# A change to a kernel

A Trainium2 kernel in Tile for eight cores. Each change is traced through the code before it is run; then its result is given, and at the end why.

## The reference

~~~python
import numpy as np
import jax
import jax.numpy as jnp
def _softmax(x, axis=-1):
    return jax.nn.softmax(x, axis=axis)
def _gelu(x):
    return jax.nn.gelu(x, approximate=True)
def _silu(x):
    return jax.nn.silu(x)
def _sigmoid(x):
    return jax.nn.sigmoid(x)
def _layernorm(x, axis=-1, eps=1e-05):
    m = jnp.mean(x, axis=axis, keepdims=True)
    v = jnp.var(x, axis=axis, keepdims=True)
    return (x - m) / jnp.sqrt(v + eps)
def _scatter_add(tgt, idx, src, axis=0):
    return tgt.at[idx].add(src)
def _segment_sum(src, seg, n):
    return jax.ops.segment_sum(src, seg, n)
kernel_name = 'mk_rec_standalone_d1_rec_r8_d2cd60'
def setup_float32(seed: int=0):
    np.random.seed(seed)
    _w = jnp.asarray
    def _rec_inputs():
        import jax
        import jax.numpy as jnp
        _rk = jax.random.key(0)
        r_inputs = -7.10856e-05 + 0.999911 * jax.random.normal(jax.random.fold_in(_rk, 1), (2048, 128, 128), jnp.float32)
        return r_inputs
    r_inputs = _rec_inputs()
    def _L0_rec_setup():
        import jax, jax.numpy as jnp
        import numpy as np
        BS, F, E = (512, 128, 128)
        A, NH = (128, 2)
        key = jax.random.key(0)
        ks = jax.random.split(key, 12)
        s = 0.02
        return {'inputs': jax.random.normal(ks[0], (BS, F, E), dtype=jnp.float32), 'unary_w': jax.random.normal(ks[1], (NH, E), dtype=jnp.float32) * s, 'unary_b': jax.random.normal(ks[2], (NH,), dtype=jnp.float32) * s, 'wq_w': jax.random.normal(ks[3], (A, E), dtype=jnp.float32) * s, 'wq_b': jax.random.normal(ks[4], (A,), dtype=jnp.float32) * s, 'wk_w': jax.random.normal(ks[5], (A, E), dtype=jnp.float32) * s, 'wk_b': jax.random.normal(ks[6], (A,), dtype=jnp.float32) * s, 'wv_w': jax.random.normal(ks[7], (A, E), dtype=jnp.float32) * s, 'wv_b': jax.random.normal(ks[8], (A,), dtype=jnp.float32) * s, 'res_w': jax.random.normal(ks[9], (E, E), dtype=jnp.float32) * s, 'res_b': jax.random.normal(ks[10], (E,), dtype=jnp.float32) * s}
    _L0_rec_all = _L0_rec_setup()
    _L0_rec_in = {k: v for k, v in _L0_rec_all.items() if k in ('unary_w', 'unary_b', 'wq_w', 'wq_b', 'wk_w', 'wk_b', 'wv_w', 'wv_b', 'res_w', 'res_b')}
    del _L0_rec_all
    return {'r_inputs': r_inputs, 'L0_rec_unary_w': _L0_rec_in['unary_w'], 'L0_rec_unary_b': _L0_rec_in['unary_b'], 'L0_rec_wq_w': _L0_rec_in['wq_w'], 'L0_rec_wq_b': _L0_rec_in['wq_b'], 'L0_rec_wk_w': _L0_rec_in['wk_w'], 'L0_rec_wk_b': _L0_rec_in['wk_b'], 'L0_rec_wv_w': _L0_rec_in['wv_w'], 'L0_rec_wv_b': _L0_rec_in['wv_b'], 'L0_rec_res_w': _L0_rec_in['res_w'], 'L0_rec_res_b': _L0_rec_in['res_b']}
def reference_float32(r_inputs, L0_rec_unary_w, L0_rec_unary_b, L0_rec_wq_w, L0_rec_wq_b, L0_rec_wk_w, L0_rec_wk_b, L0_rec_wv_w, L0_rec_wv_b, L0_rec_res_w, L0_rec_res_b):
    import jax
    import jax.numpy as jnp
    def _L0_rec_ref(inputs, unary_w, unary_b, wq_w, wq_b, wk_w, wk_b, wv_w, wv_b, res_w, res_b):
        import jax, jax.numpy as jnp
        import numpy as np
        BS, F, E = (512, 128, 128)
        A, NH = (128, 2)
        bs = inputs.shape[0]
        n_head = unary_w.shape[0]
        attn_dim = wq_w.shape[0]
        dph = attn_dim // n_head
        unary = inputs @ unary_w.T + unary_b
        unary_weight = jax.nn.softmax(unary, axis=1).reshape(bs * n_head, -1, 1)
        query = (inputs @ wq_w.T + wq_b).reshape(bs * n_head, -1, dph)
        key = (inputs @ wk_w.T + wk_b).reshape(bs * n_head, -1, dph)
        value = (inputs @ wv_w.T + wv_b).reshape(bs * n_head, -1, dph)
        mu_query = query - query.mean(axis=1, keepdims=True)
        mu_key = key - key.mean(axis=1, keepdims=True)
        pair_weight = jnp.einsum('bnd,bmd->bnm', mu_query, mu_key) / jnp.sqrt(jnp.asarray(dph, dtype=inputs.dtype))
        pair_weight = jax.nn.softmax(pair_weight, axis=2)
        attn = unary_weight + pair_weight
        output = (attn @ value).reshape(bs, -1, attn_dim)
        output = output + inputs @ res_w.T + res_b
        return output
    y = _L0_rec_ref(r_inputs, L0_rec_unary_w, L0_rec_unary_b, L0_rec_wq_w, L0_rec_wq_b, L0_rec_wk_w, L0_rec_wk_b, L0_rec_wv_w, L0_rec_wv_b, L0_rec_res_w, L0_rec_res_b)
    return y
_drawn_inputs = setup_float32
def setup_float32(seed=0):
    import zlib
    import numpy as np
    out = dict(_drawn_inputs(seed))
    spreads = {}
    factors = {'L0_rec_unary_b': 200.0,
     'L0_rec_wq_w': 8.0,
     'L0_rec_wq_b': 8.0,
     'L0_rec_wk_w': 8.0,
     'L0_rec_wk_b': 8.0}
    for name, (base, spread) in spreads.items():
        noise = np.random.default_rng([zlib.crc32(name.encode()), seed]).standard_normal(out[name].shape)
        drawn = base * np.exp(spread * noise) if base else spread * noise
        out[name] = jnp.asarray(drawn.astype(out[name].dtype))
    for name, factor in factors.items():
        out[name] = (out[name] * factor).astype(out[name].dtype)
    return out
def setup_inputs():
    return {k: jnp.asarray(v).astype(jnp.bfloat16) for k, v in setup_float32(0).items()}
def reference(**inputs):
    out = reference_float32(**{k: v.astype(jnp.float32) for k, v in inputs.items()})
    return jax.tree.map(lambda v: v.astype(jnp.bfloat16), out)
~~~

## The kernel

This version passes the check below.

~~~python
from concourse import mybir
from concourse.libnrt import logical_to_physical_core_id, PhysicalAddress
from concourse.kernels.custom_comms.operand import get_peer_info
BF = mybir.dt.bfloat16
F32 = mybir.dt.float32
AF = mybir.ActivationFunctionType
ALU = mybir.AluOpType
AX = mybir.AxisListType
R = 32
NB = 7
CH = 1024
NG = 32
def input_shard_spec():
    return {"r_inputs": (("core_a", "core_b", "hbm"), None, None)}
def _pa(arm, rank):
    base = arm.logical - arm.logical % 8
    return PhysicalAddress.from_phys(
        logical_to_physical_core_id(base + rank, arm.node_id_4, trn_type="TRN2"), node_id=arm.node_id_4)
def kernel(tc, ins, outs):
    nc = tc.nc
    PE, DV, AC, PO = nc.tensor, nc.vector, nc.scalar, nc.gpsimd
    out = outs[0]
    x = ins["r_inputs"]
    outv = out[:, :, :].rearrange("(c r h) f e -> r c h (f e)", c=8, r=R)
    xv = x[:, :, :].flatten().rearrange("(c p f) -> p c f", p=128, f=256)
    pid = nc.sync.partition_id()
    is0 = (pid == 0)
    from contextlib import ExitStack
    with ExitStack() as es:
        P1 = es.enter_context(tc.sbuf_pool(name="const", bufs=1))
        XP = es.enter_context(tc.sbuf_pool(name="xp", bufs=6))
        TP = es.enter_context(tc.sbuf_pool(name="tp", bufs=7))
        WP = es.enter_context(tc.sbuf_pool(name="wp", bufs=2))
        MP = es.enter_context(tc.sbuf_pool(name="mp", bufs=3))
        SP = es.enter_context(tc.sbuf_pool(name="sp", bufs=4))
        PQ = es.enter_context(tc.psum_pool(name="pq", bufs=2))
        PS = es.enter_context(tc.psum_pool(name="pst", bufs=2))
        PV = es.enter_context(tc.psum_pool(name="pv", bufs=1))
        PM = es.enter_context(tc.psum_pool(name="pm", bufs=2))
        xt_in = {}
        def load_x(c):
            t = XP.tile([128, 8, 256], BF, name="x")
            for k in range(2 if c else 4):
                n = 4 if c else 2
                nc.sync.dma_start(out=t[:, k * n:(k + 1) * n, :], in_=xv[:, c * 8 + k * n:c * 8 + (k + 1) * n, :])
            xt_in[c] = t
        wraw = P1.tile([128, 4, 128], BF, name="wraw")
        load_x(0)
        for i, n in enumerate(("L0_rec_wq_w", "L0_rec_wk_w", "L0_rec_wv_w", "L0_rec_res_w")):
            nc.scalar.dma_start(out=wraw[:, i, :], in_=ins[n][:, :])
        uw = P1.tile([2, 128], BF, name="uw")
        nc.scalar.dma_start(out=uw[:], in_=ins["L0_rec_unary_w"][:, :])
        b2 = P1.tile([2, 3, 64], BF, name="b2")
        for i, n in enumerate(("L0_rec_wq_b", "L0_rec_wk_b", "L0_rec_wv_b")):
            nc.scalar.dma_start(out=b2[:, i, :], in_=ins[n][:].rearrange("(j d) -> j d", j=2))
        rb2 = P1.tile([2, 64], BF, name="rb2")
        nc.scalar.dma_start(out=rb2[:], in_=ins["L0_rec_res_b"][:].rearrange("(j d) -> j d", j=2))
        load_x(1)
        idf = P1.tile([128, 128], F32, name="idf")
        PO.memset(idf[:], 0.0)
        PO.affine_select(out=idf[:], in_=idf[:], compare_op=ALU.not_equal, fill=1.0, base=0,
                         pattern=[[-1, 128]], channel_multiplier=1)
        idb = P1.tile([128, 128], BF, name="idb")
        DV.tensor_copy(idb[:], idf[:])
        hm = P1.tile([128, 4], BF, name="hm")
        DV.memset(hm[:], 0.0)
        for c in range(4):
            DV.memset(hm[32 * c:32 * c + 32, c:c + 1], 1.0 / 64)
        lsel = P1.tile([2, 128], BF, name="lsel")
        DV.tensor_copy(lsel[:].rearrange("p (l m) -> p l m", l=2), idf[0:2, 0:2].unsqueeze(2).to_broadcast([2, 2, 64]))
        jsum = P1.tile([2, 4, 32], BF, name="jsum")
        DV.memset(jsum[:], 64.0)
        DV.memset(jsum[:, :, 24:32], 0.0)
        rsel = P1.tile([2, 4, 32], BF, name="rsel")
        DV.memset(rsel[:], 0.0)
        DV.tensor_scalar(out=rsel[:, :, 24:26], in0=idf[0:2, 0:2].unsqueeze(1).to_broadcast([2, 4, 2]), scalar1=128.0,
                         scalar2=None, op0=ALU.mult)
        c2 = P1.tile([2, 2], BF, name="c2")
        DV.tensor_scalar(out=c2[:], in0=idf[0:2, 0:2], scalar1=-0.5, scalar2=None, op0=ALU.add)
        mpj = P1.tile([128, 4, 2], F32, name="mpj")
        DV.tensor_reduce(out=mpj[:], in_=idf[:].rearrange("p (a k j) -> p a j k", a=4, j=2), axis=AX.X, op=ALU.add)
        m16 = P1.tile([128, 16], F32, name="m16")
        i4 = idf[:].rearrange("p (a k j) -> p k a j", a=4, j=2)
        DV.tensor_reduce(out=m16[:], in_=i4, axis=AX.XY, op=ALU.add)
        mask = P1.tile([128, 3, 2, 2, 64], BF, name="mask")
        m12 = P1.tile([128, 3, 2, 2], F32, name="m12")
        DV.tensor_tensor(out=m12[:].rearrange("p g s h -> p (g s h)"), in0=m16[:, 0:12],
                         in1=m16[:, 12:13].to_broadcast([128, 12]), op=ALU.add)
        m16v = m12[:]
        for g4 in range(3):
            DV.tensor_copy(mask[:, g4], m16v[:, g4].unsqueeze(3).to_broadcast([128, 2, 2, 64]))
        wT = P1.tile([128, 4, 128], BF, name="wT")
        pw = PQ.tile([128, 512], F32, name="pq")
        pwb = pw[:].bitcast(BF)
        for i in range(4):
            PE.transpose(pwb[:, i * 128:(i + 1) * 128], wraw[:, i, :], idb[:])
        DV.tensor_copy(wT[:].rearrange("p a b -> p (a b)"), pwb[:, 0:512])
        wqT = [wT[:, 0, 0:64], wT[:, 0, 64:128]]
        wkT = [wT[:, 1, 0:64], wT[:, 1, 64:128]]
        wvT = [wT[:, 2, 0:64], wT[:, 2, 64:128]]
        wrT = wT[:, 3, :]
        wqa = P1.tile([128, 64], BF, name="wqa")
        t64 = P1.tile([128, 64], F32, name="t64")
        DV.tensor_tensor(out=t64[:], in0=wqT[0], in1=wqT[1], op=ALU.add)
        DV.tensor_scalar(out=wqa[:], in0=t64[:], scalar1=0.5, scalar2=None, op0=ALU.mult)
        wvs = P1.tile([128, 64], BF, name="wvs")
        DV.tensor_tensor(out=t64[:], in0=wvT[0], in1=wvT[1], op=ALU.add)
        DV.tensor_scalar(out=wvs[:], in0=t64[:], scalar1=64.0, scalar2=None, op0=ALU.mult)
        pu = PM.tile([128, 512], F32, name="pm")
        pub = pu[:].bitcast(BF)
        PE.transpose(pub[:, 0:2], uw[:], idb[0:2, 0:2])
        wu = P1.tile([128, 8, 32], BF, name="wu")
        DV.memset(wu[:], 0.0)
        for s in range(8):
            DV.tensor_copy(wu[:, s, 4 * s:4 * s + 4].rearrange("p (h j) -> p h j", h=2),
                           pub[:, 0:2].unsqueeze(1).to_broadcast([128, 2, 2]))
        pb = PQ.tile([128, 512], F32, name="pq")
        brep = b2[:, 0, :].unsqueeze(1).to_broadcast([2, 2, 64])
        bq2 = P1.tile([2, 128], BF, name="bq2")
        DV.tensor_copy(bq2[:].rearrange("p (h d) -> p h d", h=2), b2[:, 0, :].unsqueeze(1).to_broadcast([2, 2, 64]))
        bk2 = P1.tile([2, 128], BF, name="bk2")
        DV.tensor_copy(bk2[:].rearrange("p (h d) -> p h d", h=2), b2[:, 1, :].unsqueeze(1).to_broadcast([2, 2, 64]))
        PE.matmul(pb[:, 0:2], lhsT=bq2[:], rhs=c2[:], start=True, stop=True)
        PE.matmul(pb[:, 2:4], lhsT=bk2[:], rhs=idb[0:2, 0:2], start=True, stop=True)
        PE.matmul(pb[:, 64:128], lhsT=lsel[:], rhs=b2[:, 2, :], start=True, stop=True)
        PE.matmul(pb[:, 128:192], lhsT=jsum[:].rearrange("p a b -> p (a b)"), rhs=b2[:, 2, :], start=True, stop=False)
        PE.matmul(pb[:, 128:192], lhsT=rsel[:].rearrange("p a b -> p (a b)"), rhs=rb2[:], start=False, stop=True)
        bqc = P1.tile([128, 2], F32, name="bqc")
        bk = P1.tile([128, 2], F32, name="bk")
        bv = P1.tile([128, 64], F32, name="bv")
        bvs = P1.tile([128, 64], F32, name="bvs")
        DV.tensor_copy(bqc[:], pb[:, 0:2])
        DV.tensor_copy(bk[:], pb[:, 2:4])
        DV.tensor_copy(bv[:], pb[:, 64:128])
        DV.tensor_copy(bvs[:], pb[:, 128:192])
        vts = []
        for k in range(3):
            v = P1.tile([128, 16, 65], BF, name=f"v{k}")
            DV.memset(v[:, :, 64:65], 1.0)
            vts.append(v)
        slots = [P1.tile([128, 7, CH], BF, name=f"slot{i}") for i in range(NB)]
        cc = es.enter_context(tc.collective(replica_groups=[list(range(8))], shared_outs=[s[:] for s in slots], sems=2 * NB + 1))
        arr, creds, junk = cc.sems[:NB], cc.sems[NB:2 * NB], cc.sems[2 * NB]
        mines = {}
        def exchange(r):
            mine, slot = mines.pop(r), slots[r % NB]
            for arm in tc.SwitchCoreId([mybir.EngineType.Pool], n=128):
                rank = arm.logical % 8
                if rank:
                    pi = get_peer_info(arm.pa, _pa(arm, 0))
                    if r >= NB:
                        cc.wait_inc(creds[r % NB], 1, block_collective=True)
                    cc.remote_dma(slot[:, rank - 1, :], mine[:], remote_sem=arr[r % NB], pid=pi.peer_pid,
                                  routing_id=pi.peer_routing_id, dma_engine_mask=pi.peer_dma_mask)
                else:
                    if r == 0:
                        cc.wait_entry_barrier(synchronizes=[slot[:]])
                    n = 0
                    for q in range(1, 8):
                        s = _pa(arm, q)
                        n += bin(get_peer_info(s, arm.pa).peer_dma_mask).count("1")
                        if r >= NB:
                            pi = get_peer_info(arm.pa, s)
                            m = pi.peer_dma_mask & -pi.peer_dma_mask
                            cc.remote_sem_update(creds[r % NB], pid=pi.peer_pid, routing_id=pi.peer_routing_id,
                                                 dma_engine_mask=m, release=[slot[:]] if q == 1 else [], local_sem=junk)
                    if r == R - 1:
                        cc.wait_inc(junk, 7 * (R - NB), block_collective=True)
                    cc.wait_inc(arr[r % NB], n, acquire=[slot[:]])
            for q in range(8):
                src = mine[:] if q == 0 else slot[:, q - 1, :]
                dst = outv[r, q].flatten().rearrange("(c p f) -> p c f", p=128, f=256)
                nc.sync.dma_start(out=dst, in_=src.rearrange("p (c f) -> p c f", f=256), cond=is0)
        S = {}
        def batch(g):
            return (0, 0) if g == 0 else ((g - 1) // 3 + 1, (g - 1) % 3)
        def groups(b):
            return [0] if b == 0 else [g for g in range(3 * b - 2, 3 * b + 1) if g < NG]
        def pm():
            return PM.tile([128, 512], F32, name="pm")
        def st_T(g):
            if g % 2 == 0 and g // 2 + 2 < NG // 2 and g // 2 + 2 not in xt_in:
                load_x(g // 2 + 2)
            xin = xt_in[g // 2][:, (g % 2) * 4:(g % 2) * 4 + 4, :]
            d = S.setdefault(g, {})
            pt = PM.tile([128, 512], F32, name="pm")
            ptb = pt[:].bitcast(BF)
            for r in range(2):
                for p in range(4):
                    PE.transpose(ptb[:, p * 256 + r * 128:p * 256 + (r + 1) * 128], xin[:, p, r * 128:(r + 1) * 128], idb[:])
            xt = TP.tile([128, 1024], BF, name="xt")
            AC.copy(xt[:].rearrange("p (a c r) -> p a r c", a=4, r=2), ptb.rearrange("p (a r c) -> p a r c", a=4, r=2))
            d["xt"] = xt
        def st_xb(g, small):
            d = S.setdefault(g, {})
            if g % 2 == 0 and g // 2 + 2 < NG // 2 and g // 2 + 2 not in xt_in:
                load_x(g // 2 + 2)
            xin = xt_in[g // 2][:, (g % 2) * 4:(g % 2) * 4 + 4, :]
            px = small[:, 0:16]
            for p in range(4):
                for r in range(2):
                    PE.matmul(px[:, 4 * p:4 * p + 4], lhsT=xin[:, p, r * 128:(r + 1) * 128], rhs=hm[:],
                              start=(r == 0), stop=(r == 1))
            b, k = batch(g)
            if k == 0:
                S["xb", b] = TP.tile([128, 4, 4, 4], BF, name="xb", bufs=3)
                DV.memset(S["xb", b][:, :, len(groups(b)):, :], 0.0)
            xb = S["xb", b]
            AC.copy(xb[:, :, k, :], px.rearrange("p (a c) -> p a c", a=4))
            d["xb"] = xb
        def st_qb(g, small):
            d = S[g]
            pqb = small[:, 0:8]
            for h in range(2):
                PE.matmul(pqb[64 * h:64 * h + 64].rearrange("p (a s) -> p a s", a=4), lhsT=wqa[:],
                          rhs=d["xb"][:, :, batch(g)[1], h::2], start=True, stop=True)
            qb = SP.tile([128, 2, 8], F32, name="qb", bufs=5)
            DV.tensor_tensor(out=qb[:], in0=pqb.unsqueeze(1).to_broadcast([128, 2, 8]),
                             in1=bqc[:].unsqueeze(2).to_broadcast([128, 2, 8]), op=ALU.subtract)
            d["qb"] = qb
        def xhead(d, h):
            return d["xt"][:].rearrange("p (s h f) -> p s h f", h=2, f=64)[:, :, h, :]
        def st_Q(g, j):
            d = S[g]
            if j == 0:
                d["q"] = WP.tile([128, 8, 2, 64], BF, name="q")
            pq = PQ.tile([128, 512], F32, name="pq")
            for h in range(2):
                PE.matmul(pq[64 * h:64 * h + 64, :].rearrange("p (a b) -> p a b", b=64), lhsT=wqT[j], rhs=xhead(d, h),
                          start=True, stop=True)
            DV.tensor_tensor(out=d["q"][:, :, j], in0=pq[:].rearrange("p (s f) -> p s f", s=8),
                             in1=d["qb"][:, j, :].unsqueeze(2).to_broadcast([128, 8, 64]), op=ALU.subtract)
        def st_K(g, l):
            d = S[g]
            if l == 0:
                d["k"] = WP.tile([128, 8, 2, 64], BF, name="k")
            pq = PQ.tile([128, 512], F32, name="pq")
            for h in range(2):
                PE.matmul(pq[64 * h:64 * h + 64, :].rearrange("p (a b) -> p a b", b=64), lhsT=wkT[l], rhs=xhead(d, h),
                          start=True, stop=True)
            AC.activation(d["k"][:, :, l], pq[:].rearrange("p (s f) -> p s f", s=8), AF.Identity, bias=bk[:, l:l + 1])
        def st_V(g, qd):
            d = S[g]
            v = d["v"] = vts[g % 3]
            xt4 = d["xt"][:].rearrange("p (s h f) -> p s h f", s=8, h=2)
            pq = PQ.tile([128, 512], F32, name="pq")
            for s in range(4):
                for h in range(2):
                    c = (s * 2 + h) * 64
                    for l in range(2):
                        PE.matmul(pq[64 * l:64 * l + 64, c:c + 64], lhsT=xt4[:, qd * 4 + s, h], rhs=wvT[l],
                                  start=True, stop=True)
            DV.tensor_tensor(out=v[:, qd * 8:qd * 8 + 8, 0:64], in0=pq[:].rearrange("p (a b) -> p a b", b=64),
                             in1=bv[:].unsqueeze(1).to_broadcast([128, 8, 64]), op=ALU.add)
        def st_E(g, qd):
            d = S[g]
            if qd == 0:
                d["e"] = WP.tile([128, 2, 8, 128], BF, name="e")
            pst = [PS.tile([128, 512], F32, name="ps") for _ in range(2)]
            for s in range(4):
                sm = qd * 4 + s
                for h in range(2):
                    PE.matmul(pst[h][:, s * 128:(s + 1) * 128],
                              lhsT=d["k"][64 * h:64 * h + 64, sm].rearrange("p l f -> p (l f)"),
                              rhs=d["q"][64 * h:64 * h + 64, sm].rearrange("p l f -> p (l f)"),
                              start=True, stop=True)
            for h in range(2):
                AC.activation(d["e"][:, h, qd * 4:qd * 4 + 4, :].rearrange("p s n -> p (s n)"), pst[h][:], AF.Exp, scale=0.125)
        def st_Z(b):
            gs = groups(b)
            pz = pm()[:, 0:128]
            for sub in range(2 * len(gs)):
                for p in range(4):
                    PE.matmul(pz[32 * p:32 * p + 32], lhsT=wu[:, sub, :],
                              rhs=S[gs[sub // 2]]["xt"][:, (2 * p + sub % 2) * 128:(2 * p + sub % 2 + 1) * 128],
                              start=(sub == 0), stop=(sub == 2 * len(gs) - 1))
            nm = SP.tile([128, 1], F32, name="nm")
            DV.tensor_reduce(out=nm[:], in_=pz, axis=AX.X, op=ALU.max, negate=True)
            ue = SP.tile([128, 128], BF, name="ue")
            us = SP.tile([128, 1], F32, name="us")
            AC.activation(ue[:], pz, AF.Exp, bias=nm[:], accum_out=us[:])
            ui = SP.tile([128, 1], F32, name="ui")
            DV.reciprocal(ui[:], us[:])
            ri = SP.tile([128, 8], F32, name="ri")
            PO.tensor_scalar(out=ri[:], in0=mpj[:].rearrange("p a j -> p (a j)"), scalar1=ui[:], scalar2=None, op0=ALU.mult)
            um = WP.tile([128, 3, 2, 128], BF, name="um")
            for g4 in range(len(gs)):
                PO.tensor_tensor(out=um[:, g4], in0=mask[:, g4].rearrange("p s h f -> p s (h f)"),
                                 in1=ue[:].unsqueeze(1).to_broadcast([128, 2, 128]), op=ALU.mult)
            xbe = SP.tile([128, 64, 2], BF, name="xbe")
            PO.tensor_copy(xbe[:], S["xb", b][:].rearrange("p a g c -> p (a g c)").unsqueeze(2).to_broadcast([128, 64, 2]))
            S["u", b] = [um, ri, xbe]
        def st_vs(b, small):
            um, ri, xbe = S["u", b]
            pvs = small[:, 64:128]
            PE.matmul(pvs, lhsT=xbe[:].rearrange("p a b -> p (a b)"), rhs=wvs[:], start=True, stop=True)
            w0 = SP.tile([128, 64], F32, name="w0")
            DV.tensor_tensor(out=w0[:], in0=pvs, in1=bvs[:], op=ALU.add)
            wz = SP.tile([128, 4, 2, 64], BF, name="wz")
            PO.tensor_tensor(out=wz[:].rearrange("p a j d -> p (a j) d"), in0=w0[:].unsqueeze(1).to_broadcast([128, 8, 64]),
                             in1=ri[:].unsqueeze(2).to_broadcast([128, 8, 64]), op=ALU.mult)
            S["u", b] = (um, wz)
        def st_PV(g, hf):
            d = S[g]
            pv = PV.tile([128, 2, 512], F32, name="pv")
            for pp in range(2):
                p = hf * 2 + pp
                for r in range(2):
                    for j in range(2):
                        for c in range(4):
                            s, h = c // 2, c % 2
                            sm = 2 * p + s
                            n0 = j * 64 + r
                            o = (r * 2 + j) * 65
                            PE.matmul(pv[32 * c:32 * c + 32, pp, o:o + 65], lhsT=d["e"][:, h, sm, n0:n0 + 64 - r:2],
                                      rhs=d["v"][:, sm * 2 + h, :], start=True, stop=True, tile_position=(0, 32 * c))
            o4 = pv[:, :, 0:260].rearrange("p q (a b) -> p q a b", b=65)
            ri = SP.tile([128, 2, 4], F32, name="rinv")
            DV.reciprocal(ri[:], o4[:, :, :, 64])
            tmp = d["tmp", hf] = WP.tile([128, 2, 4, 64], BF, name="tmp", bufs=4)
            DV.tensor_tensor(out=tmp[:], in0=o4[:, :, :, 0:64],
                             in1=ri[:].unsqueeze(3).to_broadcast([128, 2, 4, 64]), op=ALU.mult)
        def st_add(g, hf):
            d = S[g]
            if hf == 0:
                mines[g] = MP.tile([128, CH], BF, name="mine")
            PO.tensor_tensor(out=mines[g][:, hf * 512:hf * 512 + 512], in0=d["rs", hf][:],
                             in1=d["tmp", hf][:].rearrange("p q a b -> p (q a b)"), op=ALU.add)
        def st_R(g, hf):
            d = S[g]
            b, g4 = batch(g)
            um, wz = S["u", b]
            pr = PM.tile([128, 512], F32, name="pm")
            p4 = pr[:].rearrange("p (q r a) -> p r q a", q=2, r=2)
            for r in range(2):
                PE.matmul(p4[:, r], lhsT=um[:, g4].rearrange("p s a -> p (s a)")[:, r::2],
                          rhs=wz[:, hf * 2:hf * 2 + 2].rearrange("p q j d -> p q (j d)"), start=(r == 0), stop=False,
                          skip_group_check=True)
            for pp in range(2):
                p = hf * 2 + pp
                for r in range(2):
                    PE.matmul(p4[:, r, pp], lhsT=d["xt"][:, p * 256 + r:(p + 1) * 256:2], rhs=wrT, start=False, stop=True,
                              skip_group_check=True)
            rs = d["rs", hf] = SP.tile([128, 512], BF, name="rs")
            if hf == 0:
                AC.copy(rs[:], pr[:])
            else:
                DV.tensor_copy(rs[:], pr[:])
        st_T(0)
        st_xb(0, pm())
        S["qb"] = [0]
        tdone = 1
        es.enter_context(tc.manual_schedule(engines={mybir.EngineType.PE}))
        vs_todo = None
        for t in range(-1, NG + 1):
            n, b = t + 1, t - 1
            todo = [g for g in range(tdone, NG) if g <= (t + 4 if t > 0 else 2 * t + 3)]
            tdone += len(todo)
            q_ok, e_ok, b_ok = n < NG, 0 <= t < NG, 0 <= b < NG
            for g in S["qb"]:
                st_qb(g, pm())
            S["qb"] = todo
            if q_ok:
                st_Q(n, 0)
                st_K(n, 0)
            if e_ok:
                st_E(t, 0)
            if q_ok:
                st_V(n, 0)
                st_V(n, 1)
            if b_ok:
                st_PV(b, 0)
            if todo or vs_todo is not None:
                small = pm()
                for g in todo:
                    st_xb(g, small)
                    small = pm() if g != todo[-1] else small
                if vs_todo is not None:
                    st_vs(vs_todo, small)
                    vs_todo = None
            if b_ok:
                st_R(b, 0)
                st_add(b, 0)
            for g in todo:
                st_T(g)
            if b_ok:
                st_R(b, 1)
            if q_ok:
                st_Q(n, 1)
                st_K(n, 1)
            if e_ok:
                st_E(t, 1)
            if b_ok:
                st_PV(b, 1)
                st_add(b, 1)
            for bb in range(12):
                if groups(bb) and groups(bb)[-1] < tdone and ("z", bb) not in S:
                    S["z", bb] = 1
                    st_Z(bb)
                    vs_todo = bb
            if b_ok:
                exchange(b)
~~~

## The check

Each version is built for the chip and then run in the instruction-level simulator with its race detector on. The run must end, and the outputs must be finite and agree with the reference within bounds. A version can fail by a data race, a semaphore race, a deadlock, NaN or inf, wrong values, a read of memory that it has not written, or a refusal by the build. The simulator fills memory that was never written with NaN and refuses most reads of bytes that still belong to an earlier tile. Tile gives a tile its slot at its first write; tiles of one tag take their slots in the order in which the code first writes them, while other ready work may be reordered; a deadlock over slots is found when the kernel is built.

## Change 1, to the kernel above

~~~diff
--- before.py
+++ after.py
@@ -1,4 +1,4 @@
-from concourse import mybir
+from concourse import bass, mybir
 from concourse.libnrt import logical_to_physical_core_id, PhysicalAddress
 from concourse.kernels.custom_comms.operand import get_peer_info
 BF = mybir.dt.bfloat16
@@ -6,12 +6,13 @@
 AF = mybir.ActivationFunctionType
 ALU = mybir.AluOpType
 AX = mybir.AxisListType
-R = 32
-NB = 7
+NB = 6
 CH = 1024
-NG = 32
+NG = 33
+NG0 = 256 - 7 * NG
+XB = 16
 def input_shard_spec():
-    return {"r_inputs": (("core_a", "core_b", "hbm"), None, None)}
+    return {}
 def _pa(arm, rank):
     base = arm.logical - arm.logical % 8
     return PhysicalAddress.from_phys(
@@ -21,15 +22,17 @@
     PE, DV, AC, PO = nc.tensor, nc.vector, nc.scalar, nc.gpsimd
     out = outs[0]
     x = ins["r_inputs"]
-    outv = out[:, :, :].rearrange("(c r h) f e -> r c h (f e)", c=8, r=R)
-    xv = x[:, :, :].flatten().rearrange("(c p f) -> p c f", p=128, f=256)
+    outv = out[:, :, :].rearrange("(g h) f e -> g (h f e)", h=8)
+    xg = x[:, :, :].rearrange("(g h) f e -> g (h f e)", h=8)
     pid = nc.sync.partition_id()
     is0 = (pid == 0)
+    not0 = (pid > 0)
+    base = nc.s_assert_within(not0 * (pid * NG - (NG - NG0)), 0, 256 - NG,
+                              skip_runtime_bounds_check_because="pid is in range(8)")
     from contextlib import ExitStack
     with ExitStack() as es:
         P1 = es.enter_context(tc.sbuf_pool(name="const", bufs=1))
-        XP = es.enter_context(tc.sbuf_pool(name="xp", bufs=6))
-        TP = es.enter_context(tc.sbuf_pool(name="tp", bufs=7))
+        TP = es.enter_context(tc.sbuf_pool(name="tp", bufs=6))
         WP = es.enter_context(tc.sbuf_pool(name="wp", bufs=2))
         MP = es.enter_context(tc.sbuf_pool(name="mp", bufs=3))
         SP = es.enter_context(tc.sbuf_pool(name="sp", bufs=4))
@@ -38,14 +41,16 @@
         PV = es.enter_context(tc.psum_pool(name="pv", bufs=1))
         PM = es.enter_context(tc.psum_pool(name="pm", bufs=2))
         xt_in = {}
-        def load_x(c):
-            t = XP.tile([128, 8, 256], BF, name="x")
-            for k in range(2 if c else 4):
-                n = 4 if c else 2
-                nc.sync.dma_start(out=t[:, k * n:(k + 1) * n, :], in_=xv[:, c * 8 + k * n:c * 8 + (k + 1) * n, :])
-            xt_in[c] = t
+        xring = [P1.tile([128, 4, 256], BF, name=f"x{k}") for k in range(XB)]
+        def load_x(g):
+            t = xt_in[g] = xring[g % XB]
+            src = xg[bass.ds(base + g, 1)].flatten().rearrange("(c p f) -> p c f", p=128, f=256)
+            if g == 0:
+                for k in range(2):
+                    nc.sync.dma_start(out=t[:, 2 * k:2 * k + 2], in_=src[:, 2 * k:2 * k + 2])
+            else:
+                nc.sync.dma_start(out=t[:], in_=src, **({} if g < NG0 else {"cond": not0}))
         wraw = P1.tile([128, 4, 128], BF, name="wraw")
-        load_x(0)
         for i, n in enumerate(("L0_rec_wq_w", "L0_rec_wk_w", "L0_rec_wv_w", "L0_rec_res_w")):
             nc.scalar.dma_start(out=wraw[:, i, :], in_=ins[n][:, :])
         uw = P1.tile([2, 128], BF, name="uw")
@@ -55,13 +60,19 @@
             nc.scalar.dma_start(out=b2[:, i, :], in_=ins[n][:].rearrange("(j d) -> j d", j=2))
         rb2 = P1.tile([2, 64], BF, name="rb2")
         nc.scalar.dma_start(out=rb2[:], in_=ins["L0_rec_res_b"][:].rearrange("(j d) -> j d", j=2))
-        load_x(1)
+        for g in range(XB):
+            load_x(g)
         idf = P1.tile([128, 128], F32, name="idf")
         PO.memset(idf[:], 0.0)
         PO.affine_select(out=idf[:], in_=idf[:], compare_op=ALU.not_equal, fill=1.0, base=0,
                          pattern=[[-1, 128]], channel_multiplier=1)
         idb = P1.tile([128, 128], BF, name="idb")
-        DV.tensor_copy(idb[:], idf[:])
+        PO.memset(idb[:], 0.0)
+        PO.affine_select(out=idb[:], in_=idb[:], compare_op=ALU.not_equal, fill=1.0, base=0,
+                         pattern=[[-1, 128]], channel_multiplier=1)
+        warm = P1.tile([1, 1], F32, name="warm")
+        DV.memset(warm[:], 0.0)
+        AC.activation(warm[:], warm[:], AF.Exp)
         hm = P1.tile([128, 4], BF, name="hm")
         DV.memset(hm[:], 0.0)
         for c in range(4):
@@ -164,12 +175,12 @@
                             m = pi.peer_dma_mask & -pi.peer_dma_mask
                             cc.remote_sem_update(creds[r % NB], pid=pi.peer_pid, routing_id=pi.peer_routing_id,
                                                  dma_engine_mask=m, release=[slot[:]] if q == 1 else [], local_sem=junk)
-                    if r == R - 1:
-                        cc.wait_inc(junk, 7 * (R - NB), block_collective=True)
+                    if r == NG - 1:
+                        cc.wait_inc(junk, 7 * (NG - NB), block_collective=True)
                     cc.wait_inc(arr[r % NB], n, acquire=[slot[:]])
-            for q in range(8):
+            for q in range(0 if r < NG0 else 1, 8):
                 src = mine[:] if q == 0 else slot[:, q - 1, :]
-                dst = outv[r, q].flatten().rearrange("(c p f) -> p c f", p=128, f=256)
+                dst = outv[r if q == 0 else NG0 + (q - 1) * NG + r].rearrange("(c p f) -> p c f", p=128, f=256)
                 nc.sync.dma_start(out=dst, in_=src.rearrange("p (c f) -> p c f", f=256), cond=is0)
         S = {}
         def batch(g):
@@ -179,9 +190,7 @@
         def pm():
             return PM.tile([128, 512], F32, name="pm")
         def st_T(g):
-            if g % 2 == 0 and g // 2 + 2 < NG // 2 and g // 2 + 2 not in xt_in:
-                load_x(g // 2 + 2)
-            xin = xt_in[g // 2][:, (g % 2) * 4:(g % 2) * 4 + 4, :]
+            xin = xt_in[g]
             d = S.setdefault(g, {})
             pt = PM.tile([128, 512], F32, name="pm")
             ptb = pt[:].bitcast(BF)
@@ -193,9 +202,7 @@
             d["xt"] = xt
         def st_xb(g, small):
             d = S.setdefault(g, {})
-            if g % 2 == 0 and g // 2 + 2 < NG // 2 and g // 2 + 2 not in xt_in:
-                load_x(g // 2 + 2)
-            xin = xt_in[g // 2][:, (g % 2) * 4:(g % 2) * 4 + 4, :]
+            xin = xt_in[g]
             px = small[:, 0:16]
             for p in range(4):
                 for r in range(2):
@@ -279,19 +286,19 @@
             ue = SP.tile([128, 128], BF, name="ue")
             us = SP.tile([128, 1], F32, name="us")
             AC.activation(ue[:], pz, AF.Exp, bias=nm[:], accum_out=us[:])
-            ui = SP.tile([128, 1], F32, name="ui")
-            DV.reciprocal(ui[:], us[:])
-            ri = SP.tile([128, 8], F32, name="ri")
-            PO.tensor_scalar(out=ri[:], in0=mpj[:].rearrange("p a j -> p (a j)"), scalar1=ui[:], scalar2=None, op0=ALU.mult)
             um = WP.tile([128, 3, 2, 128], BF, name="um")
             for g4 in range(len(gs)):
                 PO.tensor_tensor(out=um[:, g4], in0=mask[:, g4].rearrange("p s h f -> p s (h f)"),
                                  in1=ue[:].unsqueeze(1).to_broadcast([128, 2, 128]), op=ALU.mult)
             xbe = SP.tile([128, 64, 2], BF, name="xbe")
             PO.tensor_copy(xbe[:], S["xb", b][:].rearrange("p a g c -> p (a g c)").unsqueeze(2).to_broadcast([128, 64, 2]))
-            S["u", b] = [um, ri, xbe]
+            S["u", b] = [um, us, xbe]
         def st_vs(b, small):
-            um, ri, xbe = S["u", b]
+            um, us, xbe = S["u", b]
+            ui = SP.tile([128, 1], F32, name="ui")
+            DV.reciprocal(ui[:], us[:])
+            ri = SP.tile([128, 8], F32, name="ri")
+            PO.tensor_scalar(out=ri[:], in0=mpj[:].rearrange("p a j -> p (a j)"), scalar1=ui[:], scalar2=None, op0=ALU.mult)
             pvs = small[:, 64:128]
             PE.matmul(pvs, lhsT=xbe[:].rearrange("p a b -> p (a b)"), rhs=wvs[:], start=True, stop=True)
             w0 = SP.tile([128, 64], F32, name="w0")
@@ -342,61 +349,97 @@
                     PE.matmul(p4[:, r, pp], lhsT=d["xt"][:, p * 256 + r:(p + 1) * 256:2], rhs=wrT, start=False, stop=True,
                               skip_group_check=True)
             rs = d["rs", hf] = SP.tile([128, 512], BF, name="rs")
-            if hf == 0:
+            if hf == 1:
                 AC.copy(rs[:], pr[:])
             else:
                 DV.tensor_copy(rs[:], pr[:])
-        st_T(0)
+        es.enter_context(tc.manual_schedule(engines={mybir.EngineType.PE, mybir.EngineType.DVE, mybir.EngineType.Activation}))
+        def T(g):
+            st_T(g)
+            if g + XB < NG:
+                load_x(g + XB)
+        def xq(g):
+            st_xb(g, pm())
+            st_qb(g, pm())
+        T(0)
         st_xb(0, pm())
-        S["qb"] = [0]
-        tdone = 1
-        es.enter_context(tc.manual_schedule(engines={mybir.EngineType.PE}))
+        st_K(0, 0)
+        st_K(0, 1)
+        st_qb(0, pm())
+        st_Q(0, 0)
+        st_Q(0, 1)
+        T(1)
+        st_E(0, 0)
+        st_Z(0)
+        st_E(0, 1)
+        st_V(0, 0)
+        st_V(0, 1)
+        st_xb(1, pm())
+        st_K(1, 0)
+        st_PV(0, 0)
+        st_qb(1, pm())
+        st_vs(0, pm())
+        st_K(1, 1)
+        st_Q(1, 0)
+        st_Q(1, 1)
+        st_R(0, 0)
+        st_add(0, 0)
+        st_PV(0, 1)
+        st_R(0, 1)
+        st_add(0, 1)
+        T(2)
+        st_E(1, 0)
+        st_E(1, 1)
+        exchange(0)
+        xq(2)
+        st_V(1, 0)
+        st_V(1, 1)
+        T(3)
+        st_K(2, 0)
+        st_Q(2, 0)
+        xq(3)
+        st_Z(1)
+        st_K(2, 1)
+        st_Q(2, 1)
+        T(4)
+        st_V(2, 0)
+        st_V(2, 1)
+        st_vs(1, pm())
+        st_xb(4, pm())
+        S["qb"] = 4
         vs_todo = None
-        for t in range(-1, NG + 1):
-            n, b = t + 1, t - 1
-            todo = [g for g in range(tdone, NG) if g <= (t + 4 if t > 0 else 2 * t + 3)]
-            tdone += len(todo)
-            q_ok, e_ok, b_ok = n < NG, 0 <= t < NG, 0 <= b < NG
-            for g in S["qb"]:
-                st_qb(g, pm())
-            S["qb"] = todo
+        for t in range(2, NG + 1):
+            n, b, f = t + 1, t - 1, t + 3
+            q_ok, e_ok, f_ok = n < NG, t < NG, f < NG
             if q_ok:
+                st_K(n, 0)
                 st_Q(n, 0)
-                st_K(n, 0)
             if e_ok:
                 st_E(t, 0)
+            st_PV(b, 0)
             if q_ok:
                 st_V(n, 0)
                 st_V(n, 1)
-            if b_ok:
-                st_PV(b, 0)
-            if todo or vs_todo is not None:
-                small = pm()
-                for g in todo:
-                    st_xb(g, small)
-                    small = pm() if g != todo[-1] else small
-                if vs_todo is not None:
-                    st_vs(vs_todo, small)
-                    vs_todo = None
-            if b_ok:
-                st_R(b, 0)
-                st_add(b, 0)
-            for g in todo:
-                st_T(g)
-            if b_ok:
-                st_R(b, 1)
+            if t + 2 < NG:
+                st_qb(t + 2, pm())
+            if vs_todo is not None:
+                st_vs(vs_todo, pm())
+                vs_todo = None
+            st_R(b, 0)
+            st_add(b, 0)
+            if f_ok:
+                T(f)
             if q_ok:
                 st_Q(n, 1)
                 st_K(n, 1)
             if e_ok:
                 st_E(t, 1)
-            if b_ok:
-                st_PV(b, 1)
-                st_add(b, 1)
-            for bb in range(12):
-                if groups(bb) and groups(bb)[-1] < tdone and ("z", bb) not in S:
-                    S["z", bb] = 1
-                    st_Z(bb)
-                    vs_todo = bb
-            if b_ok:
-                exchange(b)
+            if f_ok:
+                st_xb(f, pm())
+            st_R(b, 1)
+            st_PV(b, 1)
+            st_add(b, 1)
+            if f_ok and (f % 3 == 0 or f == NG - 1):
+                vs_todo = (f + 2) // 3
+                st_Z(vs_todo)
+            exchange(b)
~~~

### Trace

1. The hunks in order:
   - Constants: `NB = 6`, `NG = 33`, `NG0 = 25`, `XB = 16`. The shard spec is empty.
   - `outv`/`xg` are viewed by group, with a register `base` and `not0`.
   - The pool `XP` goes, and `TP` drops to 6 buffers.
   - Sixteen fixed tiles `xring`; `load_x(g)` writes `xring[g % XB]`, with a `cond` from g = 25 on.
   - `idb` is made on Pool, and `warm` is added on ScalarE.
   - `exchange` uses NG and a new output index.
   - `st_T` and `st_xb` read `xt_in[g]` and no longer load.
   - `ui` and `ri` move from `st_Z` to `st_vs`.
   - The engines of the `rs` copies swap.
   - The main loop is replaced by a prologue and a loop over t from 2 to 33, with PE, DVE and Activation scheduled manually.

2. Does the uneven split cover 256 groups? NG0 = 256 - 231 = 25. For pid 1, `pid * NG - (NG - NG0)` = 33 - 8 = 25. For pid 7 it is 231 - 8 = 223, so `base + g` ends at 255. For pid 0 the factor `not0` gives 0. The store index `NG0 + (q - 1) * NG + r` gives 25 for q = 1, r = 0 and 255 for q = 7, r = 32. Core 0's own share is stored only for r < 25. The regions are disjoint and in bounds.

3. Core 0 skips loads for g = 25..32. Does it read unwritten bytes? Slot g % 16 was already filled by group g - 16 (9..16), so its data is finite, and the store of that `mine` is skipped. Nothing is unwritten.

4. Space: slots fall from 7 to 6 × 14336 B. Input tiles rise from 6 × 4096 = 24576 to 16 × 2048 = 32768 B, and one `xt` buffer of 2048 B goes. The total shrinks.

5. Semaphores: 13 are requested. Rounds r = 6..32 send 27 × 7 = 189 updates, and `cc.wait_inc(junk, 7 * (NG - NB), ...)` asks for 189. Round 6 on a sender waits on `creds[0]`, which core 0 updates once with `release=[slot[:]]` after round 0's slot has been read. `arr[0]` cannot therefore receive round 6 increments before round 0 was consumed. The counts agree.

6. Slots under manual order: does any tag's reuse precede an old tile's last read in the code?
   - Every `pm`, `pq`, `ps` and `pv` tile is consumed within the function that fills it.
   - `xt`: at trip t, `T(t + 3)` reuses the slot of group t - 3, whose `st_R` was in trip t - 2 (for t = 3, in the prologue).
   - `k` and `q`: group t + 1 reuses t - 1, read last by `st_E(t - 1, 1)`.
   - `e`: group t reuses t - 2, read last by `st_PV(t - 2, 1)` in trip t - 1 (for t = 2, in the prologue).
   - `vts[(t + 1) % 3]` last served group t - 2, also finished.
   - `um`: `st_Z(k)` in trip 3k - 3 reuses batch k - 2, whose last `st_R` was in trip 3k - 5.

   Dependencies point backward in code order, so no cycle appears.

7. Batches: at t = 3, f = 6, `st_Z(2)` uses groups 4, 5, 6, whose `xt` and `xb` exist. At t = 29, f = 32 gives (34)//3 = 11 and groups 31, 32. `st_vs(11)` runs in trip 30, and `st_R(31, 0)` in trip 32. `st_qb(4)` in trip 2 follows `st_xb(4, pm())`. The last trip, t = 33, has b = 32 and skips the rest. Order holds.

8. Small operands: Pool's memset and `affine_select` write `idb` in SBUF before the transposes. `warm` is zeroed before the activation. The `rs` copies read PSUM on ScalarE and VectorE, both of which the Trainium skill's PSUM page lists as readers. `us` has four buffers and is read at most one trip after its write. All are legal.

9. The input ring: who last wrote the bytes that `st_xb` reads? The lines are `t = xt_in[g] = xring[g % XB]`, and in `T`: `st_T(g)` then `if g + XB < NG: load_x(g + XB)`. `T(0)` transposes group 0 from `x0`, then issues `load_x(16)`, which writes `xring[16 % 16]`, the same `x0`. The next call, `st_xb(0, pm())`, takes `xin = xt_in[0]`, still that object.

10. Does the dependency tracking let `st_xb(0)` read the old contents? The load is traced before the matmuls. Tile therefore orders it after the transposes (write after read) and before the `hm` matmuls (read after write). The matmuls wait for the DMA and read group 16. The access is ordered and the bytes are written, so neither a race nor an unwritten read results.

11. Is this only a first-trip effect? In the prologue, `T(1)` precedes `st_xb(1, pm())`, `T(2)` precedes `xq(2)`, and `T(4)` precedes `st_xb(4, pm())`. In trip t = 2, `T(5)` loads group 21 into `x5`, and `st_xb(5, pm())` follows it. The condition holds for g = 0..16. At g = 17, 17 + 16 = 33 is not below NG, so groups 17..32 are right. On core 0 the `cond` suppresses loads from group 25 on, so its groups 0..8 are affected. On the other cores groups 0..16 are.

12. Does the wrong `xb` matter numerically? It feeds `qb`, the mean subtracted from the queries, and `xbe`, the value sum scaled by the unary weight. The query mean is applied before the key product and does not cancel in the softmax over keys. With query weights of 0.16 over 128 inputs, q has spread about 1.8 and its mean over 128 rows about 0.16. The wrong mean shifts logits by roughly 0.4. The value sum spreads about 2.6; times a unary weight near 1/128, the wrong sum adds an error near 0.03. The residual output spreads about 0.23, so over half the groups are off by a sizable fraction. Everything stays finite.

13. Ranking: the split, credits, slots and batches close. The ring refill before `st_xb` is certain on every schedule, since tracked dependencies enforce the wrong order. The forecast is finite wrong values; the remaining doubt is the unprinted width of the bounds.

Verdict before the run: it gives wrong values (chance of passing: 6 in 100).

### Result

The version gave wrong values.

~~~text
AssertionError: relative error 1.083352e-01 > 2e-2
assert 0.10833521950696413 < 0.02
~~~

## Trying a fix

Steps 9 to 11 found this fault; the relative error of 1.083352e-01 against 2e-2 is its result. A repair that keeps this ring of `XB` fixed tiles must issue `load_x(g + XB)` after both readers of `xt_in[g]`. The end of `st_xb`'s matmuls is the later reader in every prologue and loop pair.

~~~diff
--- before.py
+++ after.py
@@ -209,4 +209,6 @@
                     PE.matmul(px[:, 4 * p:4 * p + 4], lhsT=xin[:, p, r * 128:(r + 1) * 128], rhs=hm[:],
                               start=(r == 0), stop=(r == 1))
+            if g + XB < NG:
+                load_x(g + XB)
             b, k = batch(g)
             if k == 0:
@@ -357,6 +359,4 @@
         def T(g):
             st_T(g)
-            if g + XB < NG:
-                load_x(g + XB)
         def xq(g):
             st_xb(g, pm())
~~~

Each refill now waits for both the transposes and the `hm` matmuls of group g, so `xb` is built from group g. The load count stays 33 per core and each load is still traced before `st_T(g + XB)`. No tile or semaphore is added. The remaining risk is a second numerical fault under the first, but batches, masks and the output index traced clean, so a pass is likely. Chance of passing: 92 in 100.

The patched version passed the check.

The pass confirms that the mean and value sums now use their own group; the patched version was not run on a chip. The patch cures the fault with no more order than the second reader needs: in change 1 that reader waited for the refill, and now the refill waits for it. The trace did not go over the masks, as the try's "batches, masks and the output index traced clean" has it; their code is unchanged by change 1. "The load count stays 33 per core" holds for the code; on core 0 `not0` suppresses 8, so 25 run. No other refill needs mending.

## Why change 1 failed

The deciding rule comes from the code, with Tile ordering accesses by trace order: a reader written after a refill is given the refilled data. A chip would be harmed too, because the ordered program itself reads the wrong group. Before the change each load wrote a fresh `XP` tile, which could take an earlier tile's slot only after that tile's readers, so `xt_in` never named another group's data.

The trace in hindsight. The forecast before the first run was right, and by the real cause. Steps 9 and 10 decided it, and step 11 counted the affected groups correctly. In step 6, "`st_Z(k)` in trip 3k - 3" is false for the last batch: `st_Z(11)` runs in trip 29, as step 7 says, not in trip 30. The order still closes, since the last `st_R` of batch 9 was in trip 28. "whose last `st_R` was in trip 3k - 5" is false for k = 2: batch 0 is group 0, whose `st_R` calls stand in the prologue, still before `st_Z(2)`. Step 12 is false in "over half the groups": 17 groups on each of seven cores and 9 on core 0 make 128 of 256, exactly half. The result settles the doubt about the width of the bounds: the limit is 2e-2. The magnitudes in step 12 were estimates; the run reports only the overall error. The pass of the patched version, which moved nothing but the refill, bears out that the split, credits and batches close.

To carry over. When fresh pool tiles become a fixed ring refilled by hand, list every reader of the data that a refill overwrites and check that the refill stands after the last of them in code order, since dependency tracking will faithfully order a later reader after the refill.
